# Two cross-attention layers, each with a quantised (int8, then FP4) feed-forward block

A Trainium2 kernel in raw Bass, and a series of changes to it. Each change is traced through the code, then its result is given.

The kernel runs two cross-attention layers over eight batches, the first followed by an int8 and the second by an FP4 feed-forward block. Each engine has its own instruction list; `pipeline` walks the batches, and `ORDER` with `STAGE` says which step of the previous, current or coming batches runs next. PE transposes, projects and scores into PSUM banks, ACT and DVE read the `prep` banks out to SBUF, and SP passes the bf16 parts of queries and keys through DRAM scratch. Counting semaphores order all of this: PE waits until a bank's reader has raised its count before it writes that bank again. DVE orders dependent instructions of its own by waiting on its own increments, often through `chain`.

## The inputs

The reference program's inputs, by name, type and shape:

~~~text
x: float32 [8, 112, 256]
ctx_1024: float32 [8, 375, 256]
mask_BxS2_ik0: int32 [8, 375]
mask_BxS2_bk0: bool [8, 375]
mask_SxS2_bk1: bool [112, 375]
g_xattn: float32 [2]
g_ffn: float32 [2]
L0_xattn_w_q: float32 [256, 256]
L0_xattn_w_kv: float32 [256, 512]
L0_xattn_w_proj: float32 [256, 256]
L0_xattn_b_proj: float32 [256]
L0_xattn_g_x: float32 [256]
L0_xattn_b_x: float32 [256]
L0_xattn_g_kv: float32 [256]
L0_xattn_b_kv: float32 [256]
L0_ffn_clip_x: float32 [1]
L0_ffn_clip_down: float32 [1]
L0_ffn_w_gate: float32 [704, 256]
L0_ffn_w_up: float32 [704, 256]
L0_ffn_w_down: float32 [256, 704]
L1_xattn_Wq: float32 [256, 256]
L1_xattn_Wk: float32 [256, 256]
L1_xattn_Wv: float32 [256, 256]
L1_xattn_Wo: float32 [256, 256]
L1_xattn_bo: float32 [256]
L1_ffn_w_gate: float32 [704, 256]
L1_ffn_w_up: float32 [704, 256]
L1_ffn_w_down: float32 [256, 704]
~~~

## The kernel

This version passes the check below. Parts that the changes do not touch are left out, as marked.

~~~python
from contextlib import ExitStack
import concourse.bass as bass
from concourse import mybir
F32 = mybir.dt.float32
BF16 = mybir.dt.bfloat16
I32 = mybir.dt.int32
U32 = mybir.dt.uint32
U8 = mybir.dt.uint8
ALU = mybir.AluOpType
ACT = mybir.ActivationFunctionType
AX = mybir.AxisListType
NB, SQ, D = 8, 112, 256
SK, KC, KP = 375, 3, 125
H, HD = 16, 16
NF, FP, FC = 704, 768, 6
HALF = D // 128
GROUP = 4
NS = 3
STEPS = KC * (H // GROUP)
BLK = 16
WCOLS = FC * D
NBUF = 3
MW = -(-SK // 4)
EPS = 1e-5
QMAX = 127.0
SPLIT_TERMS = [(0, 0), (1, 0), (2, 0), (0, 1), (1, 1), (0, 2)]
ROWS_QK = HD * len(SPLIT_TERMS)
ROWS_S = ROWS_QK + 3
ROWS_T = ROWS_S + 3
FILL_PARTS = (998244352.0, 1753088.0, 2560.0)
INF = 1e30
Z_STEPS, H_STEPS = 10, 9
ROUND_INT = 1.5 * 2.0 ** 23
ROUND_FP4 = 2.0 ** 22
WHALF = FC * D // 2
TIES_DOWN = 1.0 - 2.0 ** -22
ORDER = ("N0 N1 N2 N3 qh K1 qm S0 T0 S1 kh T1 S2 T2 PV0 S3 W0 S4 T3 PV1 S5 km T4 PV2 S6 T5 PV3 S7 S8 T6 PV4 "
         "S9 T7 PV5 S10 S11 T8 PV6 S12 T9 W1 PV7 S13 T10 PV8 S14 T11 W2 PV9 S15 PV10 PV11 V0 V1 V2 X0 A QX X1 Q K0 OUT").split()
STAGE = {"T": "behind", "PV": "behind", "OUT": "behind", "S": "here", "A": "here", "K1": "ahead", "kh": "ahead",
         "qh": "ahead", "km": "ahead", "qm": "ahead", "V": "ahead", "N": "far", "QX": "far", "X": "far", "Q": "far", "K0": "far"}
BANK_OF = {"Q": (0,), "K": (1, 0), "V": (0, 1, 0), "X": (1, 1), "QX": (0,)}
A_BANK, OUT_BANK = 1, 2
class Batch:
    def __init__(self, i, c):
        self.i, self.c = i, c
        self.n = i * NBUF + c
        self.buf = c % NBUF
        self.turn = i + c // NBUF
        self.reused = not isinstance(i, int) or c >= NBUF
    def shift(self, k):
        return Batch(self.i, self.c + k)
class Fp4Tiles:
    def __init__(self, step, steps, take, parts, n):
        self.step, self.steps, self.n = step, steps, n
        self.src, self.norm, self.const, self.grid = (take(parts, [n]) for _ in range(4))
        self.scale, self.inv = (take(parts, [n // BLK]) for _ in range(2))
        self.wide = [parts, n // BLK, BLK]
    def blocks(self, tile):
        return tile.rearrange("p (r n) -> p r n", n=BLK)
def steps(behind, here, ahead, far):
    exists = {"behind": behind, "here": here, "ahead": ahead, "far": far, "side": behind and far}
    for name in ORDER:
        kind = name.rstrip("0123456789")
        stage = STAGE.get(name, STAGE.get(kind, "side"))
        if exists[stage]:
            yield kind, int(name[len(kind):] or 0), stage
def pipeline(engine, iteration):
    iteration(Batch(0, 0), False, True, True, True)
    with engine.Fori(0, 2) as i:
        for c in range(1, 1 + NBUF):
            iteration(Batch(i, c), True, True, True, True)
    iteration(Batch(0, NB - 1), True, True, False, False)
    iteration(Batch(0, NB), True, False, False, False)
def tiles_pipeline(engine, iteration):
    iteration(0, False, True, True, True)
    with engine.Fori(1, NB - 1) as b:
        iteration(b, True, True, True, True)
    iteration(NB - 1, True, True, False, False)
    iteration(NB, True, False, False, False)
def build_program(nc, a, out):
    ctx = ExitStack()
    with ctx:
        def sb(name, shape, dt=F32):
            return ctx.enter_context(nc.sbuf_tensor(name, shape, dt))
        def sem(name):
            return ctx.enter_context(nc.semaphore(name))
        psum = ctx.enter_context(nc.psum_tensor("psum", [128, 8, 512], F32))
        banks = [psum[:, i, :] for i in range(8)]
        s_bank, t_bank, pv_bank, prep = banks[0:3], banks[3:5], banks[5], banks[6:8]
        k_scr = nc.dram_tensor("k_scr", [NBUF, 3, D, SK], BF16).ap()
        q_scr = nc.dram_tensor("q_scr", [NBUF, 3, D, SQ], BF16).ap()
        keep_scr = nc.dram_tensor("keep_scr", [2, NB + 2, SK], BF16).ap()
        one_scr = nc.dram_tensor("one_scr", [2, H, SK], BF16).ap()
        fill_scr = nc.dram_tensor("fill_scr", [NB + 2, 3, SK], BF16).ap()
# ... lines 95 to 101 left out
        ln_r = sb("ln_r", [SQ, NB + 1])
        x_stat = sb("x_stat", [SQ, NB, 6])
        ctx_m = sb("ctx_m", [KP, (NB + 1) * KC])
        ctx_r = sb("ctx_r", [KP, (NB + 1) * KC])
        lt = [sb(f"ln_tmp{i}", [128, NB * KC]) for i in range(4)]
        w_q = [sb(f"w_q{l}", [128, HALF, D]) for l in range(2)]
        w_k = [sb(f"w_k{l}", [128, HALF, D]) for l in range(2)]
        w_v = [sb(f"w_v{l}", [128, HALF, D]) for l in range(2)]
        w_o = [sb(f"w_o{l}", [128, GROUP, D]) for l in range(2)]
        b_q = [sb(f"b_q{l}", [128, HALF]) for l in range(2)]
        b_k = [sb(f"b_k{l}", [128, HALF]) for l in range(2)]
        w8 = [sb(f"w8_{n}", [128, WCOLS], BF16) for n in range(3)]
        wT1 = [sb(f"wT1_{n}", [128, WCOLS]) for n in range(3)]
        w8_max = sb("w8_max", [128, FC])
        w8_inv = sb("w8_inv", [128, FC])
        s_w0 = [sb(f"s_w0_{n}", [128, FC]) for n in range(3)]
        maskqk = sb("maskqk", [SQ, SK], BF16)
        carrier = sb("carrier", [1, NS])
        gm = sb("gm", [128, 20])
        w4 = [sb(f"w4_{n}", [128, WCOLS]) for n in range(3)]
        w4_const = sb("w4_const", [128, WHALF])
        w4_scale = sb("w4_scale", [128, WHALF // BLK])
        w4_inv = sb("w4_inv", [128, WHALF // BLK])
        w4_tiny = sb("w4_tiny", [1, 2])
        ARENA = 27400
        arena = sb("arena", [128, ARENA])
        at = [0]
        def take(parts, dims, dt=F32):
            n = 1
            for d in dims:
                n *= d
            size = {F32: 1, I32: 1, U32: 1, BF16: 2, U8: 4}[dt]
            words = -(-n // size)
            words += words % 2
            v = arena[0:parts, at[0]:at[0] + words]
            at[0] += words
            assert at[0] <= ARENA, at[0]
            v = (v if dt == F32 else v.bitcast(dt))[:, 0:n]
            if len(dims) > 1:
                names = "abcd"[:len(dims)]
                v = v.rearrange(f"p ({' '.join(names)}) -> p {' '.join(names)}",
                                **{k: d for k, d in zip(names[1:], dims[1:])})
            return v
# ... lines 145 to 155 left out
        PROLOGUE = at[0]
        kx, qx, vx = [None] * NBUF, [None] * NBUF, [None] * NBUF
        for i in (0, 2, 1):
# ... lines 159 to 161 left out
            if i == 0:
                FFN = at[0]
# ... lines 164 to 170 left out
        nparts = take(SQ, [128], BF16)
        nmT = take(3 * H, [SQ], BF16)
        at[0] = PROLOGUE
        ctx_all = take(KP, [NB * KC, D])
        c_stat = take(KP, [NB * KC, 6])
        w_raw = take(128, [HALF, 4 * D])
        vecs = take(128, [4, HALF])
        bv_col = take(128, [HALF, 32])
        m_one = take(H, [SK], BF16)
        m_zero = take(H, [SK], BF16)
        m_int = take(NB + 2, [SK], I32)
        m_bytes = take(NB + 2, [MW], I32)
        m_keep = take(NB + 2, [SK])
        m_rows = take(NB + 2, [5, SK], BF16)
        mqk_bytes = take(SQ, [MW], I32)
        at[0] = FFN
        wT0 = [take(128, [WCOLS], BF16) for n in range(3)]
        assert at[0] <= FFN + H * SK // 2
        at_z = at[0]
        z = take(SQ, [NB, D])
        zr = take(SQ, [NB, D])
        at[0] = at_z
        hT = take(128, [FC, NB * SQ])
        at_z = at[0]
        zq = take(SQ, [NB, D], BF16)
        at[0] = at_z
        hq = take(128, [FC, NB * SQ], BF16)
        zT = take(128, [HALF, NB * SQ], BF16)
        sil = [take(128, [NB * SQ // 2]) for _ in range(2)]
        yt = [take(SQ, [D]) for _ in range(2)]
        sd_bc = take(SQ, [D])
        diag = take(128, [HALF, 128])
        at[0] = 0
        f_z = Fp4Tiles("zstep", Z_STEPS, take, SQ, D)
        f_h = Fp4Tiles("hstep", H_STEPS, take, SQ, NF)
        f_zq = take(SQ, [D])
        f_zT = take(128, [HALF, SQ])
        f_sil = take(SQ, [NF])
        f_hq = take(SQ, [FP])
        f_hT = take(128, [FC, SQ])
        f_o = take(SQ, [NB, D])
        x_loaded, ctx_loaded, small_loaded = sem("x_loaded"), [sem(f"ctx_loaded{i}") for i in range(2)], sem("small_loaded")
        w_o0_loaded = sem("w_o0_loaded")
        masks_loaded, w1_loaded = sem("masks_loaded"), sem("w1_loaded")
# ... lines 215 to 227 left out
        for l in range(2):
            attn.append({n: sem(f"{n}_{l}") for n in (
                "ctx_normed", "xn_ready", "xT_mm", "xT_ready", "cT_mm", "cT0_ready", "cT1_ready", "k_mm",
                "k32_ready", "kh_ready", "kr_ready", "km_ready", "kl_ready", "q_mm", "q32_ready", "qh_ready",
                "qr_ready", "qm_ready", "ql_ready", "k_stored", "q_stored", "v_mm", "v_ready", "s_mm",
                "nmax_ready", "nsplit", "nmax_split", "nmT_mm", "nmT_ready", "nmx_loaded", "t_mm", "p_ready", "pv_mm",
                "norm_step", "o_ready", "out_mm", "x_done")
# ... lines 235 to 245 left out
        def _(sp):
# ... lines 247 to 255 left out
            sp.dma_start(w_o[0][:, :, :], a["w_o0"]).then_inc(w_o0_loaded, 16)
            sp.wait_ge(one_row, 2)
            sp.dma_start(one_scr[0], m_one).then_inc(one_stored, 16)
            sp.dma_start(one_scr[1], m_zero).then_inc(one_stored, 16)
            sp.wait_ge(mask_rows_ready, 1)
            sp.dma_start(keep_scr.rearrange("l b n -> b l n"), m_rows[:, 0:2, :]).then_inc(mask_rows_stored, 16)
            sp.dma_start(fill_scr, m_rows[:, 2:5, :]).then_inc(mask_rows_stored, 16)
            sp.wait_ge(mask_rows_stored, 32)
            def load_context(l, b):
                s = attn[l]
                src = a["ctx_T" if l else "ctx_n"][bass.ds(b.n, 1)].rearrange("a p n -> p (a n)")
                dst = craw[b.buf][:, 0:HALF * SK] if l else craw[b.buf][0:KP, :]
                sp.dma_start(dst, src).then_inc(s["ctx_loaded"][b.buf], 16)
                sp.dma_start(keepb[b.buf], keep_scr[l, bass.ds(b.n, 1), :].to_broadcast([128, SK])
                             ).then_inc(s["ctx_loaded"][b.buf], 16)
            def store_keys(s, b):
                for part, split in enumerate(("kh_ready", "km_ready", "kl_ready")):
                    sp.wait_ge(s[split], b.n + 1)
                    sp.dma_start(k_scr[b.buf, part].rearrange("(f p) n -> p f n", f=HALF),
                                 kparts[:, part]).then_inc(s["k_stored"], 16)
            def place_keys(s, b):
                sp.wait_ge(s["k_stored"], (b.n + 1) * 48)
                for g, (_, part) in enumerate(SPLIT_TERMS):
                    sp.dma_start(kx[b.buf][HD * g:HD * g + HD],
                                 k_scr[b.buf, part].rearrange("(h d) n -> d h n", d=HD)
                                 ).then_inc(s["rows_loaded"][b.buf], 16)
            def constant_rows(l, i):
                sp.dma_start(kx[i][ROWS_QK:ROWS_T], one_scr[0:1].to_broadcast(
                    [ROWS_T - ROWS_QK, H, SK])).then_inc(const_rows[l], 16)
                sp.dma_start(qx[i][ROWS_QK:ROWS_T], one_scr[l:l + 1, :, 0:SQ].to_broadcast(
                    [ROWS_T - ROWS_QK, H, SQ])).then_inc(const_rows[l], 16)
            for l in range(2):
                s = attn[l]
                def load(b):
                    if b.reused and l == 0:
                        sp.wait_ge(s["k32_ready"], (b.n - 2) * HALF)
                    elif b.reused:
                        sp.wait_ge(s["v_mm"], (b.n - 2) * KC)
                    load_context(l, b)
                def store_queries(b):
                    for part, split in enumerate(("qh_ready", "qm_ready", "ql_ready")):
                        sp.wait_ge(s[split], b.n + 1)
                        sp.dma_start(q_scr[b.buf, part].rearrange("(f p) n -> p f n", f=HALF),
                                     qparts[:, part]).then_inc(s["q_stored"], 16)
                def place_queries(b):
                    sp.wait_ge(s["q_stored"], (b.n + 1) * 48)
                    for g, (part, _) in enumerate(SPLIT_TERMS):
                        sp.dma_start(qx[b.buf][HD * g:HD * g + HD],
                                     q_scr[b.buf, part].rearrange("(h d) n -> d h n", d=HD)
                                     ).then_inc(s["rows_loaded"][b.buf], 16)
                    if l == 0:
                        sp.dma_start(kx[b.buf][ROWS_QK:ROWS_S], fill_scr[bass.ds(b.n, 1)].rearrange("a r n -> r a n")
                                     .to_broadcast([3, H, SK])).then_inc(s["rows_loaded"][b.buf], 16)
                def spread(b):
                    store_queries(b)
                    store_keys(s, b)
                    place_queries(b)
                    place_keys(s, b)
                def iteration(b, behind, here, ahead, far):
                    if far:
                        load(b.shift(3))
                    if ahead:
                        spread(b.shift(1))
                    if here and not ahead and l == 0:
                        for n in range(NB, NB + 2):
                            sp.wait_ge(s["ctx_loaded"][n % NBUF], (n // NBUF + 1) * 32)
# ... lines 322 to 324 left out
                    if here:
                        sp.wait_ge(s["nmT_ready"], b.n + 1)
                        for part in range(3):
                            sp.dma_start(qx[b.buf][ROWS_S + part:ROWS_S + part + 1],
                                         nmT[part * H:(part + 1) * H, :]).then_inc(s["nmx_loaded"], 16)
                if l == 0:
                    for n in range(NBUF):
# ... lines 332 to 364 left out
        def _(pool):
# ... lines 366 to 375 left out
            for l in range(2):
# ... lines 377 to 395 left out
                def prepare(b):
                    split(b, q32, qparts, qr, "qh_ready", "qr_ready", "qm_ready", "ql_ready", "q_stored")
                    split(b, k32, kparts, kr, "kh_ready", "kr_ready", "km_ready", "kl_ready", "k_stored")
                def iteration(b, behind, here, ahead, far):
                    quantise_weights = l == 0 and behind and far
                    def carry():
                        pool.tensor_tensor(w4_tiny[:, 1:2], w4_tiny[:, 0:1], w4_tiny[:, 0:1], ALU.mult)
# ... lines 403 to 431 left out
            def rescale_z(m, first):
                pool.wait_ge(g1["zstep"], (m + 1) * Z_STEPS)
                if not first:
                    pool.wait_ge(g1["zT_mm"], m)
                pool.tensor_tensor(f_z.blocks(f_zq), f_z.blocks(f_z.grid), f_z.scale.unsqueeze(2).to_broadcast(f_z.wide), ALU.mult
                                   ).then_inc(g1["zq_ready"], 1)
# ... lines 438 to 453 left out
        def _(act):
# ... lines 455 to 473 left out
            def attention(l):
                s = attn[l]
                def prep_step(kind, k, m, l=l):
                    s = attn[l]
                    bank = prep[BANK_OF.get(kind, (0,) * 4)[k]]
                    if kind == "QX":
                        act.wait_ge(s["xT_mm"], m.n + 1)
                        act.activation(xT, bank[:, 0:HALF * SQ].rearrange("p (f n) -> p f n", f=HALF), ACT.Copy
                                       ).then_inc(s["xT_ready"], 1)
                    elif kind == "X" and l == 0:
                        act.wait_ge(s["cT_mm"], m.n * 2 + k + 1)
                        act.activation(ctxT0[:, k, :], bank[:, 0:SK], ACT.Copy).then_inc(s[f"cT{k}_ready"], 1)
                    elif kind == "Q":
                        act.wait_ge(s["q_mm"], m.n + 1)
                        if m.reused or m.c:
                            act.wait_ge(s["ql_ready"], m.n)
                        for f in range(HALF):
                            act.activation(q32[:, f, :], bank[:, f * SQ:(f + 1) * SQ], ACT.Identity, bias=b_q[l][:, f:f + 1],
                                           scale=float(HD) ** -0.5).then_inc(s["q32_ready"], 1)
                    elif kind == "V":
                        if k == 0 and m.c == l:
                            act.wait_ge(ones_beside_v[l], 1)
                        act.wait_ge(s["v_mm"], m.n * KC + k + 1)
                        act.activation(vx[m.buf][:, k, :, 0:HD],
                                       bank[0:KP, 0:D].rearrange("p (h d) -> p h d", h=H), ACT.Copy).then_inc(s["v_ready"], 1)
                    elif kind in ("kh", "qh"):
                        src, parts, name, halves = (k32, kparts, "k", HALF) if kind == "kh" else (q32, qparts, "q", HALF)
                        act.wait_ge(s[name + "32_ready"], (m.n + 1) * halves)
                        if m.reused or m.c:
                            act.wait_ge(s[name + "_stored"], m.n * 48)
                        act.activation(parts[:, 0], src, ACT.Copy).then_inc(s[name + "h_ready"], 1)
                    elif kind in ("km", "qm"):
                        src, parts, name = (kr, kparts, "k") if kind == "km" else (qr, qparts, "q")
                        act.wait_ge(s[name + "r_ready"], m.n + 1)
                        act.activation(parts[:, 1], src, ACT.Copy).then_inc(s[name + "m_ready"], 1)
# ... lines 509 to 554 left out
            def move_zT(m):
                act.wait_ge(g1["zT_mm"], m + 1)
                act.activation(f_zT, banks[6][:, 0:HALF * SQ].rearrange("p (f n) -> p f n", f=HALF), ACT.Copy
                               ).then_inc(g1["zT_ready"], 1)
# ... lines 559 to 578 left out
        def _(dve):
            count = [0]
            def chain(instruction):
                instruction.then_inc(step, 1)
                count[0] += 1
                dve.wait_ge(step, count[0])
            def moments(stat, parts, n, mean, var):
                m0, v0, m1, v1 = (stat[:, :, j] for j in (1, 2, 4, 5))
                d, q = lt[0][0:parts, 0:n], lt[1][0:parts, 0:n]
                dve.tensor_tensor(mean, m0, m1, ALU.add)
                dve.tensor_tensor(q, v0, v1, ALU.add)
                chain(dve.tensor_tensor(d, m0, m1, ALU.subtract))
                dve.tensor_scalar(mean, mean, 0.5, None, ALU.mult)
                dve.tensor_scalar(q, q, 1.0 / D, None, ALU.mult)
                chain(dve.tensor_tensor(d, d, d, ALU.mult))
                chain(dve.scalar_tensor_tensor(q, d, 0.25, q, ALU.mult, ALU.add))
                dve.tensor_scalar(var, q, EPS, None, ALU.add).then_inc(var_ready, 1)
# ... lines 596 to 645 left out
            dve.wait_ge(w0_scaled, 2 * 3)
            dve.tensor_copy(gm[0:1, 13:14], graw[0:1, 0:1]).then_inc(prologue_done, 1)
            def quantise_int8(n):
                rows = HALF if n == 2 else FC
                if n == 0:
                    dve.wait_ge(ffn_w_loaded[0], 48)
                w = wT1[n][:, :]
                w3 = w.rearrange("p (r n) -> p r n", r=rows)
                sc = s_w0[n][:, 0:rows]
                chain(dve.tensor_reduce(w8_max[:, 0:rows], w3, AX.X, ALU.max, apply_absolute_value=True))
                chain(dve.tensor_scalar(sc, w8_max[:, 0:rows], 1.0 / QMAX, 1e-30, ALU.mult, ALU.max))
                chain(dve.reciprocal(w8_inv[:, 0:rows], sc))
                for r in range(rows):
                    last = dve.tensor_scalar(w3[:, r, :], w3[:, r, :], w8_inv[:, r:r + 1], QMAX, ALU.mult, ALU.min)
                chain(last)
                chain(dve.tensor_scalar(w, w, -QMAX - 1.0, ROUND_INT, ALU.max, ALU.add))
                dve.tensor_scalar(w8[n][:, :], w, ROUND_INT, None, ALU.subtract).then_inc(wq_ready, 1)
            def attention(l):
                s = attn[l]
                def prep_step(kind, k, m, l=l):
                    s = attn[l]
                    if kind == "K":
                        dve.wait_ge(s["k_mm"], m.n * HALF + k + 1)
                        if m.reused or m.c:
                            dve.wait_ge(s["kl_ready"], m.n)
                        dve.wait_ge(s["ctx_loaded"][m.buf], (m.turn + 1) * 32)
                        dve.scalar_tensor_tensor(k32[:, k, :], prep[BANK_OF[kind][k]][:, 0:SK], b_k[l][:, k:k + 1], keepb[m.buf],
                                                 ALU.add, ALU.mult).then_inc(s["k32_ready"], 1)
                def normalise(m, k):
# ... lines 675 to 680 left out
                    elif l == 0:
                        c = k - 1
                        if c == 0:
                            dve.wait_ge(s["ctx_loaded"][m.buf], (m.turn + 1) * 32)
                        dve.tensor_scalar(craw[m.buf][0:KP, c * D:(c + 1) * D], craw[m.buf][0:KP, c * D:(c + 1) * D],
                                          ctx_m[:, bass.ds(m.n * KC + c, 1)], ctx_r[:, bass.ds(m.n * KC + c, 1)],
                                          ALU.subtract, ALU.mult).then_inc(s["ctx_normed"], 1)
                def iteration(b, behind, here, ahead, far):
                    t, m = b.shift(-1), b.shift(1)
                    for kind, k, stage in steps(behind, here, ahead, far):
                        if kind == "N":
                            normalise(b.shift(2), k)
                        elif kind == "W" and k == 0 and l == 0:
                            w = w4[b.c - 1][:, bass.ds(b.i * WHALF, WHALF)]
                            n0 = (b.n - 1) * 3
# ... lines 696 to 704 left out
                            dve.tensor_scalar(w4_inv[:, :], w4_inv[:, :], TIES_DOWN, None, ALU.mult).then_inc(w4_scaled, 1)
                        elif kind == "W" and k == 2 and l == 0:
                            dve.wait_ge(w4_abs, b.n)
                            dve.tensor_scalar(w4_const[:, :], w4_const[:, :], 1.0, ROUND_FP4 + 1.0, ALU.max, ALU.mult
                                              ).then_inc(w4_const_ready, 1)
                        elif kind == "S":
# ... lines 711 to 718 left out
                            if k == H - 1:
# ... lines 720 to 736 left out
                                dve.tensor_tensor(nparts[:, 2 * H:3 * H], nres, nparts[:, H:2 * H], ALU.subtract
                                                  ).then_inc(s["nmax_split"], 1)
                                if b.c == 0 and l == 0:
                                    quantise_int8(2)
                        elif kind == "PV" and k == STEPS - 1:
                            dve.wait_ge(s["pv_mm"], (t.n + 1) * STEPS)
                            dve.reciprocal(rden, pv_bank[:, 0:GROUP * SQ]).then_inc(s["norm_step"], 1)
                            dve.wait_ge(s["norm_step"], t.n * 2 + 1)
                            dve.memset(gm[0:1, 15:16], 0.0)
                            dve.stream_shuffle(rdup, rden, [HD + j % HD for j in range(32)]).then_inc(s["norm_step"], 1)
                            dve.wait_ge(s["norm_step"], t.n * 2 + 2)
                            dve.tensor_tensor(oT.rearrange("p g n -> p (g n)"), pv_bank[:, 0:GROUP * SQ], rdup, ALU.mult
                                              ).then_inc(s["o_ready"], 1)
                        elif kind == "OUT":
# ... lines 751 to 754 left out
                            dve.wait_ge(s["x_done"], t.n + 2)
                            dve.memset(gm[0:1, 14:15], 0.0)
                            dve.bn_stats(x_stat[:, bass.ds(t.n, 1), :].rearrange("p a n -> p (a n)"), xt)
                            if l == 0 and here and not ahead:
                                dve.wait_ge(s["k32_ready"], NB * HALF + 1)
                                for j in range(HALF):
                                    prep_step("K", j, Batch(0, 0), 1)
                        elif stage in ("ahead", "far"):
                            prep_step(kind, k, m if stage == "ahead" else b.shift(2))
                dve.memset(gm[0:1, 15:16], 0.0).then_inc(s["o_ready"], 1)
                dve.memset(gm[0:1, 14:15], 0.0).then_inc(s["x_done"], 1)
                for c in range(2):
                    for k in range(1 + KC):
                        normalise(Batch(0, c), k)
                for kind, k, m in first_steps(l):
                    if kind == "X" and k == 0 and m.c == 1 and l == 0:
                        quantise_int8(0)
                    prep_step(kind, k, m)
                if l == 0:
                    quantise_int8(1)
                pipeline(dve, iteration)
            def token_norms(n_std):
                chain(dve.memset(gm[0:1, 12 + n_std:13 + n_std], 0.0))
                moments(x_stat[:, :, :], SQ, NB, ln_m[:, 0:NB], ve)
                dve.wait_ge(std_ready, n_std)
                chain(dve.reciprocal(ln_r[:, 0:NB], lt[3][0:SQ, 0:NB]))
            def global_max(n, parts, scale_of, scale, inverse):
                dve.wait_ge(g0["colT_mm"], n + 1)
                dve.tensor_reduce(gm[0:1, 1:2], prep[1][0:1, 0:parts], AX.X, ALU.max).then_inc(g0["max_ready"], 1)
                dve.wait_ge(g0["bc_mm"], n + 1)
                chain(dve.tensor_scalar(scale, prep[1][:, 1:2], scale_of, 1.0 / QMAX, ALU.mult, ALU.mult))
                chain(dve.reciprocal(inverse, scale))
            attention(0)
            token_norms(4)
            for b in range(NB):
                last = dve.tensor_scalar(z[:, b, :], x[:, b, :], ln_m[:, b:b + 1], ln_r[:, b:b + 1], ALU.subtract, ALU.mult)
            chain(last)
            dve.tensor_reduce(gm[0:SQ, 0:1], z, AX.XY, ALU.max, apply_absolute_value=True).then_inc(g0["col_ready"], 1)
            global_max(0, SQ, gates[:, 4:5], gm[:, 2:3], gm[:, 3:4])
            chain(dve.tensor_scalar(zr, z, gm[0:SQ, 3:4], QMAX, ALU.mult, ALU.min))
            chain(dve.tensor_scalar(z, zr, -QMAX - 1.0, ROUND_INT, ALU.max, ALU.add))
            dve.tensor_scalar(zq, z, ROUND_INT, None, ALU.subtract).then_inc(g0["zq_ready"], 1)
            dve.tensor_scalar(s_w0[0][:, :], s_w0[0][:, :], gm[:, 2:3], None, ALU.mult)
            dve.tensor_scalar(s_w0[1][:, :], s_w0[1][:, :], gm[:, 2:3], None, ALU.mult)
            for f in range(HALF):
                last = dve.tensor_scalar(diag[:, f, :], ident[:, :], s_w0[2][:, f:f + 1], None, ALU.mult)
            chain(last)
            dve.tensor_copy(gm[0:1, 13:14], gm[0:1, 2:3]).then_inc(g0["diag_ready"], 1)
            dve.wait_ge(g0["zT_mm"], 2)
            dve.tensor_copy(zT[:, 1, :], banks[1].bitcast(BF16)[:, 0:NB * SQ]).then_inc(g0["zT1_ready"], 1)
            NH = NB * SQ // 2
            for n in range(2 * FC):
# ... lines 807 to 811 left out
                if hf:
                    dve.wait_ge(g0["h_ready"], n + 1)
                    last = dve.tensor_reduce(gm[:, 4 + f:5 + f], hT[:, f, :], AX.X, ALU.max, apply_absolute_value=True)
            chain(last)
            dve.tensor_reduce(gm[:, 0:1], gm[:, 4:4 + FC], AX.X, ALU.max).then_inc(g0["col_ready"], 1)
            global_max(1, 128, gates[:, 5:6], gm[:, 10:11], gm[:, 11:12])
            chain(dve.tensor_scalar(gm[:, 12:13], gm[:, 10:11], gates[:, 2:3], None, ALU.mult))
            dve.wait_ge(g0["sd_mm"], 1)
            dve.tensor_scalar(sd_bc, banks[6][0:SQ, 0:D], gm[0:SQ, 12:13], None, ALU.mult)
            for q in range(4):
                cols = slice(q * 2 * SQ, (q + 1) * 2 * SQ)
                chain(dve.tensor_scalar(hT[:, :, cols], hT[:, :, cols], gm[:, 11:12], QMAX, ALU.mult, ALU.min))
                last = dve.tensor_scalar(hT[:, :, cols], hT[:, :, cols], -QMAX - 1.0, ROUND_INT, ALU.max, ALU.add)
                if q:
# ... lines 826 to 842 left out
            def tokens(b):
                return x[:, bass.ds(b, 1), :].rearrange("p a n -> p (a n)")
            def quantise(chains, b, behind):
                done = {q.step: 0 for q, _ in chains}
                def each(instruction):
                    for q, m in chains:
                        if done[q.step]:
                            dve.wait_ge(g1[q.step], m * q.steps + done[q.step])
                        instruction(q, m).then_inc(g1[q.step], 1)
                        done[q.step] += 1
# ... lines 853 to 868 left out
                def constant(q, m):
                    if q is f_h:
                        dve.wait_ge(g1["habs_ready"], m + 1)
                    return dve.tensor_scalar(q.const, q.const, 1.0, ROUND_FP4, ALU.max, ALU.mult)
# ... lines 873 to 897 left out
            def finish(m):
                dve.wait_ge(g1["down_mm"], m + 1)
                dve.scalar_tensor_tensor(f_o[:, bass.ds(m, 1), :].rearrange("p a n -> p (a n)"), banks[7][0:SQ, 0:D],
                                         gates[0:SQ, 3:4], tokens(m), ALU.mult, ALU.add).then_inc(g1["y_ready"], 1)
            def ffn_iteration(b, behind, here, ahead, far):
                if here:
                    quantise([(f_h, b)] + [(f_z, b + 2)] * far, b, behind)
                else:
                    finish(b - 1)
# ... lines 907 to 910 left out
        def _(pe):
# ... lines 912 to 929 left out
                    if n >= reuse:
                        pe.wait_ge(wT_ready[layer], n - reuse + 1)
                    for j, c in enumerate(blocks):
                        if layer == 0:
                            last = pe.transpose(banks[bank].bitcast(BF16)[:, 128 * j:128 * j + 128], w8[m][:, c:c + 128], identb[:, 0, :])
                        else:
                            last = pe.transpose(banks[bank][:, 128 * j:128 * j + 128], w4[m][:, c:c + 128], ident[:, :])
                    last.then_inc(wT_mm[layer], 1)
            def attention(l):
                s = attn[l]
                def prep_step(kind, k, m, l=l):
                    s = attn[l]
                    ctxT = craw[m.buf][:, 0:HALF * SK].rearrange("p (f n) -> p f n", f=HALF) if l else ctxT0
                    bank = prep[BANK_OF.get(kind, (0,) * 4)[k]]
                    if kind == "QX":
                        pe.wait_ge(s["xn_ready"], m.n + 1)
                        if m.reused or m.c:
                            pe.wait_ge(s["v_ready"], m.n * KC)
                            if l and m.c == 1:
                                pe.wait_ge(s["q32_ready"], m.n * HALF)
                        elif l:
                            pe.wait_ge(s["v_ready"], KC)
                        for f in range(HALF):
                            last = pe.transpose(bank[:, f * SQ:(f + 1) * SQ], xn[:, f * 128:f * 128 + 128], ident[0:SQ, 0:SQ])
                        last.then_inc(s["xT_mm"], 1)
                    elif kind == "X" and l == 0:
                        if k == 0:
                            pe.wait_ge(s["ctx_normed"], m.n * KC + KC)
                            if m.reused or m.c:
                                pe.wait_ge(s["v_ready"], m.n * KC - 1)
                        else:
                            pe.wait_ge(s["cT0_ready"], m.n + 1)
                        for c in range(KC):
                            last = pe.transpose(bank[:, c * KP:(c + 1) * KP], craw[m.buf][0:KP, c * D + k * 128:c * D + k * 128 + 128], ident[0:KP, 0:KP])
                        last.then_inc(s["cT_mm"], 1)
                    elif kind == "Q":
                        pe.wait_ge(s["xT_ready"], m.n + 1)
                        for f in range(HALF):
                            for kk in range(HALF):
                                last = pe.matmul(bank[:, f * SQ:(f + 1) * SQ], w_q[l][:, kk, f * 128:f * 128 + 128], xT[:, kk, :],
                                                 start=kk == 0, stop=kk == HALF - 1)
                        last.then_inc(s["q_mm"], 1)
                    elif kind == "K":
                        if l and not m.reused and m.c == 0:
                            pe.wait_ge(s["ctx_loaded"][m.buf], 32)
                        elif k == 1:
                            pe.wait_ge(s["q32_ready"], (m.n + 1) * HALF)
                        elif l == 0:
                            pe.wait_ge(s["cT1_ready"], m.n + 1)
                        else:
                            pe.wait_ge(s["ctx_loaded"][m.buf], (m.turn + 1) * 32)
                        for kk in range(HALF):
                            last = pe.matmul(bank[:, 0:SK], w_k[l][:, kk, k * 128:k * 128 + 128], ctxT[:, kk, :],
                                             start=kk == 0, stop=kk == HALF - 1)
                        last.then_inc(s["k_mm"], 1)
                    elif kind == "V":
                        if k == 0:
                            pe.wait_ge(s["k32_ready"], (m.n + 1) * HALF)
                        elif k == 2:
                            pe.wait_ge(s["v_ready"], m.n * KC + 1)
                        for kk in range(HALF):
                            last = pe.matmul(bank[0:KP, 0:D], ctxT[:, kk, k * KP:(k + 1) * KP], w_v[l][:, kk, :],
                                             start=kk == 0, stop=kk == HALF - 1)
                        last.then_inc(s["v_mm"], 1)
                def iteration(b, behind, here, ahead, far):
                    t, m = b.shift(-1), b.shift(1)
                    for kind, k, stage in steps(behind, here, ahead, far):
# ... lines 997 to 1000 left out
                        elif kind == "S":
                            if k == 0 and b.c == 0:
                                pe.wait_ge(const_rows[l], 16 * 2 * NBUF)
                            if k == 0:
                                pe.wait_ge(s["rows_loaded"][b.buf], (b.turn + 1) * 16 * (2 * len(SPLIT_TERMS) + (l == 0)))
                            if k >= NS or b.reused or b.c:
                                pe.wait_ge(s["nmax_ready"], b.n * H + k + 1 - NS)
                            if k == A_BANK and (b.reused or b.c):
                                pe.wait_ge(s["nmT_ready"], b.n)
                            if k == OUT_BANK and (b.reused or b.c):
                                pe.wait_ge(s["x_done"], b.n)
                            rows = ROWS_QK if l else ROWS_S
                            dst = s_bank[k % NS][0:SQ, 0:SK]
                            pe.matmul(dst, qx[b.buf][0:rows, k, :], kx[b.buf][0:rows, k, :], start=True, stop=True
                                      ).then_inc(s["s_mm"], 1)
                        elif kind == "T":
# ... lines 1017 to 1024 left out
                            for j in range(GROUP):
                                h = GROUP * g + j
                                last = pe.matmul(t_bank[k % 2][0:KP, j * SQ:(j + 1) * SQ], kx[t.buf][0:ROWS_T, h, c * KP:(c + 1) * KP],
                                                 qx[t.buf][0:ROWS_T, h, :], start=not l, stop=True, skip_group_check=True)
                            last.then_inc(s["t_mm"], 1)
                        elif kind == "PV":
                            c, g = divmod(k, H // GROUP)
                            pe.wait_ge(s["p_ready"], t.n * STEPS + k + 1)
                            if k == 0:
                                pe.wait_ge(s["o_ready"], t.n + 1)
                                pe.wait_ge(s["v_ready"], (t.n + 1) * KC)
                            for j in range(GROUP):
                                last = pe.matmul(pv_bank[32 * j:32 * j + 32, g * SQ:(g + 1) * SQ], vx[t.buf][:, c, GROUP * g + j, :],
                                                 pr[k % 3][:, j * SQ:(j + 1) * SQ], start=c == 0 and g == 0, stop=c == KC - 1,
                                                 skip_group_check=True)
                            last.then_inc(s["pv_mm"], 1)
                        elif kind == "OUT":
                            if l == 0 and here and not ahead:
                                pe.wait_ge(w1_loaded, 64)
                                pe.wait_ge(s["k32_ready"], NB * HALF + 1)
                                pe.wait_ge(s["q32_ready"], (NB + 1) * HALF)
                                for j in range(HALF):
                                    prep_step("K", j, Batch(0, 0), 1)
                            if l == 0 and not here:
                                for j in range(KC):
                                    prep_step("V", j, Batch(0, 0), 1)
                                pe.wait_ge(wq_ready, 3)
                                pe.wait_ge(s["nmT_ready"], NB)
                                pe.wait_ge(attn[1]["v_ready"], KC)
                                transpose_weights(0, 0, 6)
                            pe.wait_ge(s["o_ready"], t.n + 2)
                            if not here:
                                pe.wait_ge(s["x_done"], b.n)
                            for g in range(GROUP):
                                last = pe.matmul(s_bank[OUT_BANK][0:SQ, 0:D], oT[:, g, :], w_o[l][:, g, :], start=g == 0, stop=g == GROUP - 1)
                            last.then_inc(s["out_mm"], 1)
                        elif stage in ("ahead", "far"):
                            prep_step(kind, k, m if stage == "ahead" else b.shift(2))
                if l:
# ... lines 1064 to 1069 left out
            def global_max(n, parts):
                pe.wait_ge(g0["col_ready"], n + 1)
                pe.transpose(prep[1][0:1, 0:parts], gm[0:parts, 0:1], ident[0:parts, 0:parts]).then_inc(g0["colT_mm"], 1)
                pe.wait_ge(g0["max_ready"], n + 1)
                pe.matmul(prep[1][:, 1:2], ones[0:1, :], gm[0:1, 1:2], start=True, stop=True).then_inc(g0["bc_mm"], 1)
            attention(0)
            pe.wait_ge(attn[0]["x_done"], NB + 1)
# ... lines 1077 to 1090 left out
            NH = NB * SQ // 2
# ... lines 1092 to 1119 left out
            def transpose_z(m):
                pe.wait_ge(g1["zq_ready"], m + 1)
                for kk in range(HALF):
                    last = pe.transpose(banks[6][:, kk * SQ:(kk + 1) * SQ], f_zq[:, kk * 128:kk * 128 + 128], ident[0:SQ, 0:SQ])
                last.then_inc(g1["zT_mm"], 1)
# ... lines 1125 to 1174 left out
def kernel(**inputs):
# ... lines 1176 to 1179 left out
    def rows(w):
        return np.ascontiguousarray(w.reshape(-1, 128, w.shape[1]).transpose(1, 0, 2))
    def padded_heads(w, bias):
        o = np.zeros((4, 32, GROUP, D), w.dtype)
        o[:, 0:HD] = w.reshape(H // GROUP, GROUP, HD, D).transpose(1, 2, 0, 3)
        o[0, HD, 0] = bias
        return o.reshape(128, GROUP, D)
    def pad(w, axis, n):
        return np.concatenate([w, np.zeros([n - s if k == axis else s for k, s in enumerate(w.shape)], w.dtype)], axis)
    def words(mask):
        return np.ascontiguousarray(pad(mask, 1, 4 * MW)).view(np.int32)
# ... lines 1191 to 1213 left out
    for name, t in arrays.items():
        given[f"in_{name}"] = np.ascontiguousarray(t)
        aps[name] = nc.dram_tensor(f"in_{name}", t.shape, mybir.dt.from_np(t.dtype), kind="ExternalInput").ap()
    out = nc.dram_tensor("out_0", (SQ, NB, D), F32, kind="ExternalOutput").ap()
# ... lines 1218 to 1221 left out
~~~

## The check

Each version is built for the chip and then run in the instruction-level simulator with its race detector on. The run must end, and the outputs must be finite and agree with the reference within bounds. A version can fail by a data race (a PSUM bank conflict among them), a semaphore race, a deadlock, NaN or inf, wrong values, a read of memory that it has not written, or a refusal by the build. The simulator fills memory that was never written with NaN and refuses most reads of bytes that still belong to an earlier tile.

## Change 1, to the kernel above

~~~diff
--- before.py
+++ after.py
@@ -945,8 +945,6 @@
                         pe.wait_ge(s["xn_ready"], m.n + 1)
                         if m.reused or m.c:
                             pe.wait_ge(s["v_ready"], m.n * KC)
-                            if l and m.c == 1:
-                                pe.wait_ge(s["q32_ready"], m.n * HALF)
                         elif l:
                             pe.wait_ge(s["v_ready"], KC)
                         for f in range(HALF):
~~~

The change removes PE's wait on `q32_ready` before the `QX` transposes of the second batch in the second layer. Two things are to be checked: whether ACT's `Q` reads of `prep[0]` for the first batch are finished before those transposes write that bank, and whether in every later batch the remaining `v_ready` wait orders `QX` after the previous `Q` reads.

`prep` is `banks[6:8]`, and `BANK_OF` gives index 0 to both `Q` and `QX`, so both write bank 6. For batch 0, PE's `Q` matmuls raise `q_mm`; ACT then reads the bank in two activations, each raising `q32_ready` by 1. The deleted wait asked for 1 * 2, which only those matmuls make possible, so batch 1's `QX` stands behind them on PE's queue.

The wait left is `v_ready` at 1 * 3. Layer one's last `OUT` already runs `prep_step("V", j, Batch(0, 0), 1)`, and PE passes `pe.wait_ge(attn[1]["v_ready"], KC)` there. The count is therefore met before the second layer begins. `xn_ready` reports the SBUF input. PE can transpose into bank 6 while ACT reads it, which the Trainium skill's PSUM page lists as a collision.

From batch 2 on, `K1` of the previous batch waits for `(m.n + 1) * HALF` on `q32_ready` and precedes `QX` on PE's queue. Batch 0's `K1` took the `ctx_loaded` branch, which skips that wait, so batch 1 races.

Verdict: it fails with a data race.

Result: the version failed with a data race.

~~~text
PsumBankConflict: PSUM bank conflict (core 0): Activation READ(psum) and the earlier PE WRITE(psum) both use PSUM bank 6, partitions 0-31, and nothing orders them: the earlier instruction is PE instruction #1348 and engine Activation is only synchronized with PE instructions through #1346. Two engines may not access one 2048-byte PSUM bank within the same 32-partition quadrant at the same time, reads included and whether or not their bytes overlap (here partitions 0-127 on PE and 0-127 on Activation): the bank is one single-ported RAM per partition and the hardware does not arbitrate. On trn2 the NEFF runs to completion and NRT reports TRAINIUM_NC_ERROR_TYPE_PSUM_COLLISION (NRT_EXEC_COMPLETED_WITH_ERR, code 1004), a colliding read can return corrupted data and a colliding Activation or DVE write is mostly dropped; measured for every pairing of a PE write, an Activation read or write and a DVE read or write in one block, clean across quadrants and across banks. Order the two with a semaphore wait, or put them on different banks. (neuron-cc's scheduler fences such pairs, in a pass concourse does not run; Tile serializes the accesses to each PSUM bank.)
[cut]
~~~

## Change 2, to the kernel above

~~~diff
--- before.py
+++ after.py
@@ -774,7 +774,7 @@
                     quantise_int8(1)
                 pipeline(dve, iteration)
             def token_norms(n_std):
-                chain(dve.memset(gm[0:1, 12 + n_std:13 + n_std], 0.0))
+                chain(dve.memset(gm[0:1, 14:15], 0.0))
                 moments(x_stat[:, :, :], SQ, NB, ln_m[:, 0:NB], ve)
                 dve.wait_ge(std_ready, n_std)
                 chain(dve.reciprocal(ln_r[:, 0:NB], lt[3][0:SQ, 0:NB]))
~~~

The change makes the `memset` that opens `token_norms` write column 14 of `gm` instead of column `12 + n_std`. Two things are to be checked: whether column 14 of `gm` holds no value that any engine still needs at that point, and whether the chained `memset` still ensures that the last `bn_stats` write to `x_stat` has landed before `moments` reads it.

Column 14 of `gm` is a filler target. One `memset` before the pipeline writes it to raise `x_done`, and each `OUT` step writes it again with `dve.memset(gm[0:1, 14:15], 0.0)`. All of these store 0.0, as does the new one, so no needed value is lost.

`bn_stats` writes `x_stat` in `OUT`, and the `memset` of `token_norms` follows it on DVE's queue. `chain` makes DVE wait for that `memset` before `moments`. The Trainium skill's VectorE page says a semaphore removes the stale read, and DVE waits on one here, so this place holds for any column.

What remains is the write itself. `attention(0)` ends with `iteration(Batch(0, NB), True, False, False, False)`, whose last step is `OUT` with `t.n` = 7. DVE waits for `x_done` at 9, then issues the column 14 `memset` and `bn_stats`, neither with an increment. `token_norms(4)` writes the same element next. The last awaited increment predates the first of these writes, so the race detector finds two unordered writes. On a chip both store 0.0, and no harm follows.

Verdict: it fails with a data race.

Result: the version failed with a data race.

~~~text
RaceCondition: Single-core race (core 0)
WRITE(gm) without proper synchronization with prior op WRITE(gm) which is DVE instruction #418, but this WRITE is only synchronized with DVE instructions through #417.
Prior Instruction I-2800 : DVE Memset wait:S[x_done_0]>=9 out=[dt.float32@gm_set+14:[[20, 1], [1, 1]]] mode=Const constant=0 
Current Instruction I-2802 : DVE Memset out=[dt.float32@gm_set+14:[[20, 1], [1, 1]]] mode=Const constant=0  update:S[vector_step]++1
~~~

## Change 3, to the kernel above

This one passes the check and is taken as given; later changes start from it.

~~~diff
--- before.py
+++ after.py
@@ -1042,7 +1042,7 @@
                             if l == 0 and here and not ahead:
                                 pe.wait_ge(w1_loaded, 64)
                                 pe.wait_ge(s["k32_ready"], NB * HALF + 1)
-                                pe.wait_ge(s["q32_ready"], (NB + 1) * HALF)
+                                pe.wait_ge(s["v_ready"], NB * KC)
                                 for j in range(HALF):
                                     prep_step("K", j, Batch(0, 0), 1)
                             if l == 0 and not here:
~~~

## Change 4, on top of change 3

~~~diff
--- before.py
+++ after.py
@@ -117,7 +117,7 @@
         s_w0 = [sb(f"s_w0_{n}", [128, FC]) for n in range(3)]
         maskqk = sb("maskqk", [SQ, SK], BF16)
         carrier = sb("carrier", [1, NS])
-        gm = sb("gm", [128, 20])
+        gm = sb("gm", [128, 16])
         w4 = [sb(f"w4_{n}", [128, WCOLS]) for n in range(3)]
         w4_const = sb("w4_const", [128, WHALF])
         w4_scale = sb("w4_scale", [128, WHALF // BLK])
@@ -774,7 +774,7 @@
                     quantise_int8(1)
                 pipeline(dve, iteration)
             def token_norms(n_std):
-                chain(dve.memset(gm[0:1, 12 + n_std:13 + n_std], 0.0))
+                chain(dve.memset(gm[0:1, 14:15], 0.0))
                 moments(x_stat[:, :, :], SQ, NB, ln_m[:, 0:NB], ve)
                 dve.wait_ge(std_ready, n_std)
                 chain(dve.reciprocal(ln_r[:, 0:NB], lt[3][0:SQ, 0:NB]))
~~~

The change narrows `gm` from 20 columns to 16 and makes the `memset` in `token_norms` write column 14. Two things are to be checked: whether every remaining access to `gm`, on all engines, stays within 16 columns, and whether writing column 14 there overwrites no needed value and still orders the last `bn_stats` write to `x_stat` before `moments` reads it.

The printed slices of `gm` on DVE are columns 0 to 3, `gm[:, 4:4 + FC]` ending at 10, 10 to 13, and the fillers `14:15` and `15:16`; PE uses `gm[0:parts, 0:1]` and `gm[0:1, 1:2]`. In the version it starts from, `token_norms(4)` reached 12 + 4 = 16, and that write now lands in column 14. The printed accesses fit 16 columns.

Column 14 receives only 0.0 from the filler `memset` instructions, so its contents do not suffer. `bn_stats` precedes the new `memset` on DVE's strict FIFO queue, and `chain` waits for the `memset` before `moments` reads `x_stat`, so that order holds too.

The neighbouring write to column 14 decides. In the closing iteration, batch 8 with `t.n` = 7, `OUT` passes `dve.wait_ge(s["x_done"], t.n + 2)` at 9. It then issues `dve.memset(gm[0:1, 14:15], 0.0)` and `bn_stats`, both without `then_inc`. The `memset` of `token_norms` comes straight after, and DVE has awaited nothing newer than `x_done` = 9. The two writes of one element are unordered for the race detector, although on a chip either order leaves 0.0.

Verdict: it fails with a data race.

Result: the version failed with a data race.

~~~text
RaceCondition: Single-core race (core 0)
WRITE(gm) without proper synchronization with prior op WRITE(gm) which is DVE instruction #418, but this WRITE is only synchronized with DVE instructions through #417.
Prior Instruction I-2800 : DVE Memset wait:S[x_done_0]>=9 out=[dt.float32@gm_set+14:[[16, 1], [1, 1]]] mode=Const constant=0 
Current Instruction I-2802 : DVE Memset out=[dt.float32@gm_set+14:[[16, 1], [1, 1]]] mode=Const constant=0  update:S[vector_step]++1
~~~
